# A change to a kernel

A Trainium2 kernel in raw Bass for eight cores. Each change is traced through the code before it is run; then its result is given, and at the end why.

## The inputs

From the reference program:

~~~python
kernel_name = 'mk_seq_postln_d1_jaxref_1024_1a40e1'
def setup_inputs(seed: int = 0):
    np.random.seed(seed)
    _w = jnp.asarray
    def _L0_attn_setup():
        import jax, jax.numpy as jnp
        import numpy as np
        import math
        B, N, E, D = (4, 8192, 1024, 64)
        key = jax.random.key(seed)
        kx, kq, kk, kv, ko = jax.random.split(key, 5)
        x = jax.random.normal(kx, (B, N, E), dtype=jnp.float32)
        wq = jnp.sign(jax.random.normal(kq, (D, E), dtype=jnp.float32)) / math.sqrt(E)
        wk = jnp.sign(jax.random.normal(kk, (D, E), dtype=jnp.float32)) / math.sqrt(E)
        wv = jnp.sign(jax.random.normal(kv, (D, E), dtype=jnp.float32)) / math.sqrt(E)
        wo = jnp.sign(jax.random.normal(ko, (E, D), dtype=jnp.float32)) / math.sqrt(D)
        return {'x': x, 'wq': wq, 'wk': wk, 'wv': wv, 'wo': wo}
    _L0_attn_in = _L0_attn_setup()
    def _L0_ffn_setup():
        import jax, jax.numpy as jnp
        import numpy as np
        D_IN, D_HID = (1024, 4096)
        def _ternary(key, shape):
            return jax.random.randint(key, shape, -1, 2).astype(jnp.float32)
        def _tlin(x, w, s):
            return jnp.einsum('bsi,oi->bso', x, w) * s
        key = jax.random.key(seed)
        ks = jax.random.split(key, 12)
        inv = lambda fan: 1.0 / np.sqrt(fan).astype(np.float32)
        return {'x': jax.random.normal(ks[0], (4, 2048, D_IN), dtype=jnp.float32), 'w1_w': _ternary(ks[1], (D_HID, D_IN)), 'w1_s': jax.random.uniform(ks[2], (D_HID,), dtype=jnp.float32) * inv(D_IN), 'w2_w': _ternary(ks[3], (D_HID, D_IN)), 'w2_s': jax.random.uniform(ks[4], (D_HID,), dtype=jnp.float32) * inv(D_IN), 'h1_w': _ternary(ks[5], (D_HID, D_HID)), 'h1_s': jax.random.uniform(ks[6], (D_HID,), dtype=jnp.float32) * inv(D_HID), 'h2_w': _ternary(ks[7], (D_HID, D_HID)), 'h2_s': jax.random.uniform(ks[8], (D_HID,), dtype=jnp.float32) * inv(D_HID), 'w3_w': _ternary(ks[9], (D_IN, D_HID)), 'w3_s': jax.random.uniform(ks[10], (D_IN,), dtype=jnp.float32) * inv(D_HID)}
    _L0_ffn_in = _L0_ffn_setup()
    _d = {
        "L0_attn_x": _L0_attn_in["x"],
        "L0_attn_wq": _L0_attn_in["wq"],
        "L0_attn_wk": _L0_attn_in["wk"],
        "L0_attn_wv": _L0_attn_in["wv"],
        "L0_attn_wo": _L0_attn_in["wo"],
        "L0_ffn_w1_w": _L0_ffn_in["w1_w"],
        "L0_ffn_w1_s": _L0_ffn_in["w1_s"],
        "L0_ffn_w2_w": _L0_ffn_in["w2_w"],
        "L0_ffn_w2_s": _L0_ffn_in["w2_s"],
        "L0_ffn_h1_w": _L0_ffn_in["h1_w"],
        "L0_ffn_h1_s": _L0_ffn_in["h1_s"],
        "L0_ffn_h2_w": _L0_ffn_in["h2_w"],
        "L0_ffn_h2_s": _L0_ffn_in["h2_s"],
        "L0_ffn_w3_w": _L0_ffn_in["w3_w"],
        "L0_ffn_w3_s": _L0_ffn_in["w3_s"],
    }
    _x0 = _d["L0_attn_x"]
    _d["L0_attn_x"] = jax.random.normal(jax.random.fold_in(jax.random.key(seed), 1), (1, 16384, 1024), dtype=_x0.dtype)
    del _x0
    return _d
~~~

## The kernel

This version passes the check below. Parts that the changes do not touch are left out, as marked.

~~~python
import math
import numpy as np
import concourse.bass as bass
import concourse.mybir as mybir
from concourse.bass_utils import run_bass_kernel_spmd
from contextlib import ExitStack
F32 = mybir.dt.float32
BF16 = mybir.dt.bfloat16
AF = mybir.ActivationFunctionType
ALU = mybir.AluOpType
NTOK = 16384
E = 1024
EC = E // 128
D = 64
H = 4096
HC = H // 128
OWN = 2048
NG = NTOK // 512
HALF = 1024
CH = 2048
NS = 2
# ... lines 22 to 28 stand in the diff
W3BEGIN = (3, 1, 2, 0)
# ... lines 30 to 42 stand in the diff
    def din(name, shape):
        return nc.dram_tensor(name, shape, F32, kind="ExternalInput").ap()
# ... lines 45 to 48 left out
    w12 = din("w12", [32, 128, CH])
    h1 = din("h1", [64, 128, CH])
    h2 = din("h2", [64, 128, CH])
    w3 = din("w3", [16, 128, CH])
    scv = din("scv", [128, 128])
    s3v = din("s3v", [128, E])
# ... lines 55 to 60 stand in the diff
        return EE(nc.sbuf_tensor(name, shape, dt))
    def sem(name):
        return EE(nc.semaphore(name))
    def sems(name, n):
        return [sem(f"{name}{i}") for i in range(n)]
    R0 = sb("R0", [128, 4 * 8192], BF16)
    R1 = sb("R1", [128, 2 * 8192], BF16)
    S = sb("S", [128, 40960], BF16)
    WST = sb("WST", [128, NS * CH], F32)
    WR = sb("WR", [128, 3 * UNIT], BF16)
    T3 = sb("T3", [128, 1536], F32)
    SC = sb("SC", [128, 128], F32)
# ... lines 73 to 80 left out
    RS = sb("RS", [128, 32], F32)
    NMR = sb("NMR", [128, 32], F32)
    P = [EE(nc.psum_tensor(f"P{i}", [128, 1024], F32)) for i in range(4)]
    R0F = R0[:].bitcast(F32)
    R1F = R1[:].bitcast(F32)
    SF = S[:].bitcast(F32)
# ... lines 87 to 104 left out
    X1T = R1[:, 0:8192]
# ... lines 106 to 110 left out
    def w3b(j):
        return S[:, j * CH:(j + 1) * CH]
    S3B = SF[:, 16384:17408]
    TS = T3[:, 0:1024]
# ... lines 115 to 117 left out
    T_22 = T3[:, 1024:1536]
# ... lines 119 to 122 left out
    def r0(hi, g, ic, n=1):
        q = (2 * hi + g) * 8192 + ic * 512
        return R0[:, q:q + 512 * n]
    def r1(hi, ic, n=1):
        return R1[:, hi * 8192 + ic * 512:hi * 8192 + (ic + n) * 512]
    def asum_at(u, f, i, n=1):
        o = u * 10240 + f * 2048 + i * 512
        return S[:, o:o + 512 * n]
# ... lines 131 to 138 left out
    s_xzl, s_xzs = sems("s_xzl", 3), sems("s_xzs", 3)
    s_x1ts, s_x1tl, s_x1c = sem("s_x1ts"), sem("s_x1tl"), sem("s_x1c")
    s_att, s_sum, s_mm2, s_sq, s_var, s_sd, s_rs, s_nmr, s_x1b, s_ln, s_tp, s_te = (
        sem("s_att"), sem("s_sum"), sem("s_mm2"), sem("s_sq"), sem("s_var"), sem("s_sd"),
        sem("s_rs"), sem("s_nmr"), sem("s_x1b"), sem("s_ln"), sem("s_tp"), sem("s_te"))
    s_lna, s_yl = sem("s_lna"), sem("s_yl")
    s_nmb, s_ssb = sem("s_nmb"), sem("s_ssb")
    s_tv = sem("s_tv")
    s_wl, s_cast = sems("s_wl", 4), sem("s_cast")
    s_m1, s_sil, s_hv = sem("s_m1"), sem("s_sil"), sem("s_hv")
    s_wc, s_wa, s_ws, s_sa = sem("s_wc"), sem("s_wa"), sem("s_ws"), sem("s_sa")
    s_un, s_pr = sem("s_un"), sem("s_pr")
    s_k1, s_k3, s_d1, s_d2, s_d3, s_d6, s_c, s_gel = (
# ... lines 152 to 171 stand in the diff
    def chunk_done(h, c):
        return c + 5 if h == 0 and c < 4 else 64 * h + 2 * c + 2
    def wait_unit(eng, h, n):
        pi, u = n // 4, n % 4
        if u == 3:
            eng.wait_ge(s_pr, 7 * (32 * h + pi + 1))
        else:
            eng.wait_ge(s_un, 3 * (32 * h + pi) + u + 1)
    with nc.Block() as block:
        @block.gpsimd
        def _(g):
            g.memset(CST[:], EPS).then_inc(s_eps, 1)
            g.memset(IDB[:], 0.0).then_inc(s_id, 1)
            g.wait_ge(s_id, 1)
# ... lines 186 to 191 stand in the diff
                if g >= 4:
                    s_.wait_ge(s_xc, g - 3)
                if g < NG - 1:
                    s_.dma_start(out=xst(g), in_=xg[g]).then_inc(s_xl[g % 4], 16)
                else:
                    for i in range(4):
# ... lines 198 to 219 stand in the diff
            load_x(0)
            s_.dma_start(out=WST[0:D, CH:CH + E], in_=wot).then_inc(s_wol, 16)
            for g in range(1, 4):
                load_x(g)
            s_.dma_start(out=SC[:], in_=scv).then_inc(s_scl, 16)
# ... lines 225 to 229 left out
            load_xnat(4)
            load_xnat(5)
# ... lines 232 to 239 stand in the diff
            for u in range(21, 24):
                s_.wait_ge(s_xzs[u % 3], 16 * (u // 3 + 1))
            s_.wait_ge(s_yl, 16)
        @block.tensor
        def _(t):
            def attn(k, dst):
                for e in range(2):
                    mm = t.matmul(dst[:, e * 512:(e + 1) * 512], qt(k),
# ... lines 248 to 271 left out
            def energy(g):
                t.wait_ge(s_kve, g + 1)
                for i in range(4):
                    mm = t.matmul(P[2][0:D, 0:D], kvb(g, i * 128 + 64, i * 128 + 128),
                                  kvb(g, i * 128, i * 128 + 64),
                                  start=(g == 0 and i == 0), stop=(g == NG - 1 and i == 3))
                mm.then_inc(s_en, 1)
            def keep_busy(n, dst=P[3][:, 512:1024]):
                for _ in range(n):
# ... lines 281 to 295 stand in the diff
                    if m == 4 and h == 0:
# ... lines 297 to 308 stand in the diff
                            t.wait_ge(s_sum, 5)
                            attn(6, P[0])
                        if w == 0 and h == 0 and (m == 2 or m == 3):
                            turn_first(2 * m)
                            turn_first(2 * m + 1)
                        if w == 0 and h == 0 and 8 <= m < 40:
                            k = 8 + (m - 8) // 4
                            if m % 4 == 0:
                                t.wait_ge(s_te, k - 2)
                                attn(k, P[3])
                            if m % 4 == 3:
                                turn(k)
                    mm.then_inc(s_m1, 1)
# ... lines 322 to 334 stand in the diff
                    if pi == 1:
                        t.wait_ge(s_hv, 64 * h + 64)
                    else:
                        t.wait_ge(s_gel, 4 * (Q - 1))
                elif j - 1 == J1:
# ... lines 340 to 350 left out
            def operand(st, f, ic):
                if f == -1:
                    return r1(0, ic) if st else r0(0, 0, ic)
                if f == -2:
                    return r1(1, ic) if st else r0(1, 1, ic)
                return asum_at(ic // 4, f, ic % 4)
            def hidden(h, st):
                for q in range(16):
# ... lines 359 to 374 stand in the diff
                            if u == 3:
                                mm.then_inc(s_pr, 1)
                        if u < 3:
                            mm.then_inc(s_un, 1)
            def last(h):
                def product(tile, ic, e):
                    return t.matmul(P[W3PAIR[tile % 4]][:, e * 512:(e + 1) * 512],
                                    r0(ic // 16, tile // 4, ic % 16)[:, (tile % 4) * 128:
                                                                     (tile % 4 + 1) * 128],
                                    w3b(ic // 2)[:, (ic % 2) * E + e * 512:
# ... lines 385 to 391 stand in the diff
                        t.wait_ge(s_k1, Q)
                    if tile == 1:
# ... lines 394 to 399 left out
                    for ic in range(4):
                        for e in range(2):
# ... lines 402 to 412 stand in the diff
                            mm = product(tile, ic, e)
                    mm.then_inc(s_w3, 1)
                for tile in range(4, 8):
                    t.wait_ge(s_sum, 16 + 8 * h + tile - 3)
                    if h == 1 and tile == 7:
                        for e in range(2):
                            for ic in range(HC):
                                mm = product(tile, ic, e)
# ... lines 421 to 481 left out
            for k in range(3, 6):
                t.wait_ge(s_sum, k - 2)
                attn(k, pair(k))
            keep_busy(14)
            for j in range(4):
# ... lines 487 to 492 stand in the diff
        @block.scalar
        def _(s):
            def square(k, z, dump):
                s.wait_ge(s_sum, k + 1)
                s.activation(dump, z, AF.Square, bias=0.0, scale=1.0,
                             accum_out=SSQ[:, k:k + 1]).then_inc(s_sq, 1)
            def root(k, n=1):
                s.wait_ge(s_var, (k + 4) // 4 if n == 4 else k - 5)
                s.activation(SD[:, k:k + n], VAR[:, k:k + n], AF.Sqrt, bias=CST[:, 0:1],
                             scale=1.0).then_inc(s_sd, 1)
# ... lines 503 to 540 left out
            def final_halves():
                k, u = 31, 23
                for e in range(2):
                    s.wait_ge(s_sum, k + 1 + e)
                    s.activation(x1b(e)[:, 0:512], xz(u)[:, e * 512:(e + 1) * 512], AF.Square,
                                 bias=0.0, scale=1.0,
# ... lines 547 to 549 left out
                s.activation(xz(u)[:, 512:1024], xz(u)[:, 512:1024], AF.Identity,
                             bias=NMR[:, k:k + 1], scale=RS[:, k:k + 1]).then_inc(s_lna, 1)
# ... lines 552 to 567 stand in the diff
                    if h == 0 and (m == 2 or m == 3):
                        put_first(2 * m)
                        put_first(2 * m + 1)
                    if h == 0 and 8 <= m < 40 and m % 4 == 3:
                        prep(8 + (m - 8) // 4)
# ... lines 573 to 581 stand in the diff
                        square(k, xz(k - 8), DUMP)
                        root(k)
                    if h == 0 and m % 4 == 1 and m // 4 < 8:
                        k = m // 4
                        s.wait_ge(s_sum, k + 1)
                        s.dma_start(out=x1s[k * 128:(k + 1) * 128, :],
# ... lines 588 to 594 stand in the diff
                s.activation(dst, b, AF.Gelu, bias=0.0,
                             scale=SC[:, 64 + 32 * st + oc:65 + 32 * st + oc]).then_inc(s_gel, 1)
            def hidden(h, st):
                if st == 0:
                    for u in range(8 * h + 5, 8 * h + 8):
                        s.wait_ge(s_xzs[u % 3], 16 * (u // 3 + 1))
                for q in range(16):
# ... lines 602 to 610 stand in the diff
                    if Q >= 1:
                        s.wait_ge(s_c, 4 * Q)
                    s.copy(T_S1, bank(pi, J1)).then_inc(s_k1, 1)
                    s.wait_ge(s_pr, 7 * Q + J3 + 1)
                    s.copy(T_S3, bank(pi, J3)).then_inc(s_k3, 1)
# ... lines 616 to 635 left out
            for gr in range(2):
# ... lines 637 to 641 left out
                s.activation(x1p(k), xnat(k), AF.Identity, bias=NMR[:, k:k + 1],
                             scale=RS[:, k:k + 1]).then_inc(s_x1c, 1)
# ... lines 644 to 647 left out
            load_xz(0)
# ... lines 649 to 654 stand in the diff
                s.dma_start(out=S3B, in_=s3v).then_inc(s_s3l, 16)
                load_xz(8 + 8 * h)
                load_xz(9 + 8 * h)
                for tile in range(8):
# ... lines 659 to 663 left out
                    if h == 0 and tile == 0:
                        s.wait_ge(s_x1ts, 16)
                        s.dma_start(out=X1T, in_=x1t).then_inc(s_x1tl, 16)
# ... lines 667 to 683 stand in the diff
                v.scalar_tensor_tensor(MM[:, k:k + n], NM[:, k:k + n], 1.0 / (E * E),
                                       NM[:, k:k + n], ALU.mult, ALU.mult).then_inc(s_mm2, 1)
                v.wait_ge(s_sq, k + n)
                v.wait_ge(s_mm2, i)
                v.scalar_tensor_tensor(VAR[:, k:k + n], SSQ[:, k:k + n], 1.0 / E,
                                       MM[:, k:k + n], ALU.mult,
                                       ALU.subtract).then_inc(s_var, 1)
# ... lines 691 to 734 left out
            def final_norm(h, tile):
                k = 16 + 8 * h + tile
                u = 8 + 8 * h + tile
                statistics(k, 1)
                factors(k, 1)
                v.tensor_scalar(xz(u), xz(u), RS[:, k:k + 1], NMR[:, k:k + 1], ALU.mult,
                                ALU.add).then_inc(s_ln, 1)
# ... lines 742 to 771 left out
            def total(out, a, b, op):
                return v.tensor_tensor(out, a, b, op)
            def sums(h, p):
                v.wait_ge(s_hv, 64 * h + max(4 * p + 4, 8 if h == 0 else 0))
                if h == 0 and p == 4:
                    v.wait_ge(s_xns, 64)
                if h == 0 and p == 8:
                    v.wait_ge(s_xns, 128)
                if h == 0 and p == 12:
                    v.wait_ge(s_x1ts, 16)
                a11, a12, a21, a22 = r0(0, 0, p), r0(0, 1, p), r0(1, 0, p), r0(1, 1, p)
                u, i = p // 4, p % 4
                total(asum_at(u, 0, i), a11, a22, ALU.add)
                total(asum_at(u, 1, i), a12, a22, ALU.subtract)
                total(asum_at(u, 2, i), a21, a11, ALU.subtract)
                total(asum_at(u, 3, i), a11, a12, ALU.add)
                total(asum_at(u, 4, i), a21, a22, ALU.add).then_inc(s_sa, 1)
            def sums4(h, u):
                wait_unit(v, h, 60 + u)
                v.wait_ge(s_gel, 4 * (32 * h + 4 * u + 4))
                a11, a12, a21, a22 = (r1(0, 4 * u, 4), r0(0, 1, 4 * u, 4), r0(1, 0, 4 * u, 4),
                                      r1(1, 4 * u, 4))
                total(asum_at(u, 0, 0, 4), a11, a22, ALU.add)
                total(asum_at(u, 1, 0, 4), a12, a22, ALU.subtract)
# ... lines 796 to 809 stand in the diff
                                      bank(pi, J7))
                v.wait_ge(s_k1, Q + 1)
                v.wait_ge(s_pr, 7 * Q + J2 + 1)
                if Q >= 1:
                    v.wait_ge(s_c, 4 * Q)
                total(T_22, T_S1, m2, ALU.subtract).then_inc(s_d1, 1)
# ... lines 816 to 823 left out
                v.wait_ge(s_pr, 7 * Q + J6 + 1)
                v.wait_ge(s_d2, Q + 1)
                total(m6, T_22, m6, ALU.add).then_inc(s_c, 1)
                v.wait_ge(s_pr, 7 * Q + J5 + 1)
                total(T_S1, T_S1, m5, ALU.subtract).then_inc(s_d6, 1)
                v.wait_ge(s_d6, Q + 1)
# ... lines 830 to 877 stand in the diff
            for g in range(NG):
# ... lines 879 to 908 left out
            add_first(6, P[0])
            add_first(7, P[1])
            statistics(4, 4)
            cast(0, 2)
            factors(4, 4)
# ... lines 914 to 924 stand in the diff
                    final_norm(h, tile)
                if h == 0:
                    for c in range(3):
                        cast(1, c)
# ... lines 929 to 933 left out
def kernel(**inputs):
    def arr(k):
        return np.asarray(inputs[k], dtype=np.float32)
    x = arr("L0_attn_x").reshape(NTOK, E)
    xg = np.ascontiguousarray(
        x.reshape(NG, 512, EC, 128).transpose(0, 3, 2, 1)).reshape(NG, 128, 4096)
    kqv = np.concatenate([arr("L0_attn_wk"), arr("L0_attn_wv"), arr("L0_attn_wq")], axis=0)
    kqv = kqv.reshape(192, EC, 128).transpose(2, 1, 0).reshape(128, EC * 192)
    def cols(k):
# ... lines 943 to 959 stand in the diff
            arr("L0_ffn_w3_w").reshape(E, 16, 2, 128).transpose(1, 3, 2, 0)).reshape(16, 128, CH),
        "scv": np.ascontiguousarray(np.concatenate(
            [cols("L0_ffn_w1_s"), cols("L0_ffn_w2_s"), cols("L0_ffn_h1_s"),
             cols("L0_ffn_h2_s")], axis=1)),
        "s3v": np.ascontiguousarray(np.broadcast_to(arr("L0_ffn_w3_s")[None, :], (128, E))),
# ... lines 965 to 977 left out
~~~

## The check

Each version is built for the chip and then run in the instruction-level simulator with its race detector on. The run must end, and the outputs must be finite and agree with the reference within bounds. A version can fail by a data race, a semaphore race, a deadlock, NaN or inf, wrong values, a read of memory that it has not written, or a refusal by the build. The simulator fills memory that was never written with NaN and refuses most reads of bytes that still belong to an earlier tile.

## Change 1, to the kernel above

~~~diff
--- before.py
+++ after.py
@@ -22,7 +22,6 @@
 NB = 5
 CTX_SCALE = math.sqrt(3.0 / D)
 EPS = 1e-5
-PER_HALF = 176
 FIRST = [(m % 4, m // 4) for m in range(8)]
 TURNS = (0, 3, 1, 2, 4, 7, 5, 6)
 W3PAIR = (2, 0, 1, 3)
@@ -30,13 +29,36 @@
 PRODUCTS = ((6, 0), (0, 1), (5, -1), (1, 2), (3, 3), (4, -2), (2, 4))
 J1, J3, J2, J4, J6, J5, J7 = range(7)
 UNIT = 7 * 512
-def slot_of(c):
-    j = c - 160
-    return c % 2 if j < 5 else (2, 3, 1, 0)[(j - 5) % 4]
-SLOT = [slot_of(n % PER_HALF) for n in range(2 * PER_HALF)]
+DIRECT = 3
+PREPARED = HC - DIRECT
+SEVEN = (J2, J3, J1, J4, J5, J6, J7)
+PAIR1 = (2, 0, 1, 2, 3, 0)
+def ring_of(h):
+    r = []
+    for n in range(128):
+        if h == 0 and n % 4 == 2 and 2 <= n // 4 < 2 + PREPARED:
+            r.append(("e", n // 4 - 2 + DIRECT))
+        r.append(("u", n))
+    return r
+RING = [ring_of(0), ring_of(1)]
+TURN = [{entry: r for r, entry in enumerate(RING[h])} for h in range(2)]
+CAST0 = (0, len(RING[0]))
+def staged_of(h):
+    a = [("a", c) for c in range(HC if h == 0 else DIRECT)]
+    return a + RING[h] + [("w", j) for j in range(16)]
+STAGED = [(h, kind, i) for h in range(2) for kind, i in staged_of(h)]
+AT = {entry: n for n, entry in enumerate(STAGED)}
+def slot_of(n):
+    h, kind, i = STAGED[n]
+    if kind == "w" and i >= 5:
+        return (2, 3, 1 - h, h)[(i - 5) % 4]
+    return (n - AT[h, "a", 0] + 1 - h) % 2
+SLOT = [slot_of(n) for n in range(len(STAGED))]
 BEFORE = [max([p for p in range(n) if SLOT[p] == SLOT[n]], default=-1)
-          for n in range(2 * PER_HALF)]
-LOADS = [SLOT[:n + 1].count(SLOT[n]) for n in range(2 * PER_HALF)]
+          for n in range(len(STAGED))]
+LOADS = [SLOT[:n + 1].count(SLOT[n]) for n in range(len(STAGED))]
+def cast_number(h, kind, i):
+    return 48 * h + i + 1 + ((HC, DIRECT)[h] if kind == "w" else 0)
 _CACHE = {}
 def build():
     nc = bass.Bass("TRN2", target_bir_lowering=False, dynamic_dma_scratch_size=2048)
@@ -55,6 +77,7 @@
     y = nc.dram_tensor("y", [OWN, E], F32, kind="ExternalOutput").ap()
     x1s = nc.dram_tensor("x1s", [OWN, E], F32).ap()
     x1t = nc.dram_tensor("x1t", [128, EC * HALF], BF16).ap()
+    w12p = nc.dram_tensor("w12p", [HC, 128, UNIT], BF16).ap()
     ctx = ExitStack()
     EE = ctx.enter_context
     def sb(name, shape, dt):
@@ -152,20 +175,48 @@
         sem("s_k1"), sem("s_k3"), sem("s_d1"), sem("s_d2"), sem("s_d3"), sem("s_d6"),
         sem("s_c"), sem("s_gel"))
     s_w3, s_s3 = sem("s_w3"), sem("s_s3")
+    s_sp, s_wp, s_fs = sem("s_sp"), sems("s_wp", 3), sem("s_fs")
+    s_q1, s_q2, s_q3, s_q4, s_q5, s_q6, s_q7 = (
+        sem("s_q1"), sem("s_q2"), sem("s_q3"), sem("s_q4"), sem("s_q5"), sem("s_q6"), sem("s_q7"))
+    s_sn1, s_sn2, s_sn3, s_t, s_v, s_c21, s_c12, s_c22, s_x, s_y, s_c11 = (
+        sem("s_sn1"), sem("s_sn2"), sem("s_sn3"), sem("s_t"), sem("s_v"), sem("s_c21"),
+        sem("s_c12"), sem("s_c22"), sem("s_x"), sem("s_y"), sem("s_c11"))
+    s_sl1, s_sl2 = sem("s_sl1"), sem("s_sl2")
     WRF = WR[:].bitcast(F32)
     def wst(n):
         i = SLOT[n]
         return WST[:, i * CH:(i + 1) * CH] if i < 2 else WRF[:, (i - 2) * CH:(i - 1) * CH]
-    def wr1(c):
-        return WR[:, ((c + 3) % NB) * CH:((c + 3) % NB + 1) * CH]
-    def wru(n, f, k=1):
-        return WR[:, (n % 3) * UNIT + f * 512:(n % 3) * UNIT + (f + k) * 512]
+    def wr1(h, c):
+        o = c * UNIT if h else ((c + 3) % NB) * CH
+        return WR[:, o:o + CH]
+    def wru(h, r, f, k=1):
+        o = (r + 2 * h) % 3 * UNIT + f * 512
+        return WR[:, o:o + k * 512]
+    def wrp(c, f, k=1):
+        return WR[:, (c % 3) * UNIT + f * 512:(c % 3) * UNIT + (f + k) * 512]
+    def x1f(f, i):
+        if f in (-1, 1):
+            return X1T[:, i * HALF + (512 if f == 1 else 0):i * HALF + (1024 if f == 1 else 512)]
+        if f in (-2, 2):
+            return X1T[:, (4 + i) * HALF + (512 if f == -2 else 0):
+                       (4 + i) * HALF + (1024 if f == -2 else 512)]
+        o = 8192 + {0: 1, 3: 2, 4: 0}[f] * 2048 + i * 512
+        return R1[:, o:o + 512]
+    def sbank(c, j):
+        b = (7 * (c - DIRECT) + SEVEN.index(j) + 3) % 8
+        return P[b // 2][:, (b % 2) * 512:(b % 2) * 512 + 512]
+    def sm1(k):
+        return R1F[:, 7168 + (k % 2) * 512:7168 + (k % 2) * 512 + 512]
+    def sm2(k):
+        return SF[:, 16384 + (k % 2) * 512:16384 + (k % 2) * 512 + 512]
+    def sm3(k):
+        return SF[:, 17408 + (k % 2) * 512:17408 + (k % 2) * 512 + 512]
     def stage1_part(h, m):
         return FIRST[m] if h == 0 and m < 8 else (m // 2, m % 2)
     def out_chunk(c):
         return c // 2 + 16 * (c % 2)
-    def pair(m):
-        return P[(m + 2) % 3]
+    def pair(m, h=0):
+        return P[PAIR1[m]] if h else P[(m + 2) % 3]
     def bank(pi, j):
         b = (7 * pi + j + 6) % 8
         return P[b // 2][:, (b % 2) * 512:(b % 2) * 512 + 512]
@@ -186,6 +237,23 @@
             g.affine_select(out=IDB[:], in_=IDB[:], compare_op=ALU.not_equal, fill=1.0,
                             base=0, pattern=[[-1, 128]],
                             channel_multiplier=1).then_inc(s_id, 1)
+            for c in range(DIRECT, HC):
+                k = c - DIRECT
+                g.wait_ge(s_sn2, k + 1)
+                g.wait_ge(s_sn3, k + 1)
+                if k >= 1:
+                    g.wait_ge(s_y, k)
+                g.tensor_tensor(T_22, sm3(k), sm2(k), ALU.subtract).then_inc(s_t, 1)
+                g.wait_ge(s_sn1, k + 1)
+                g.wait_ge(s_t, k + 1)
+                g.tensor_tensor(sm1(k), sm1(k), T_22, ALU.add).then_inc(s_v, 1)
+                g.wait_ge(s_c21, k + 1)
+                g.wait_ge(s_c12, k + 1)
+                g.wait_ge(s_v, k + 1)
+                g.tensor_tensor(T_22, sm2(k), sm3(k), ALU.subtract).then_inc(s_x, 1)
+                g.wait_ge(s_c22, k + 1)
+                g.wait_ge(s_x, k + 1)
+                g.tensor_tensor(sm1(k), sm1(k), T_22, ALU.add).then_inc(s_y, 1)
         @block.sync
         def _(s_):
             def load_x(g):
@@ -198,22 +266,32 @@
                         s_.dma_start(out=xst(g)[:, i * 1024:(i + 1) * 1024],
                                      in_=xg[g][:, i * 1024:(i + 1) * 1024]).then_inc(s_xe[i], 16)
             def load_chunk(n):
-                h, c = n // PER_HALF, n % PER_HALF
-                src = (w12[c] if c < 32 else h1[c - 32] if c < 96 else
-                       h2[c - 96] if c < 160 else w3[c - 160])
+                h, kind, i = STAGED[n]
+                src = (h1[i] if i < 64 else h2[i - 64]) if kind == "u" else \
+                    w3[i] if kind == "w" else w12[i]
                 if n < NS:
                     s_.wait_ge(s_kc, 2)
-                elif c == 165 or c == 166:
+                elif kind == "w" and (i == 5 or i == 6):
                     s_.wait_ge(s_pr, 224 * (h + 1))
                 else:
-                    ph, pc = BEFORE[n] // PER_HALF, BEFORE[n] % PER_HALF
-                    if pc < 32:
-                        s_.wait_ge(s_cast, 48 * ph + pc + 1)
-                    elif pc < 160:
-                        s_.wait_ge(s_wc, 128 * ph + pc - 31)
+                    ph, pk, p = STAGED[BEFORE[n]]
+                    if pk == "a" or pk == "w":
+                        s_.wait_ge(s_cast, cast_number(ph, pk, p))
                     else:
-                        s_.wait_ge(s_cast, 48 * ph + pc - 127)
+                        s_.wait_ge(s_wc, CAST0[ph] + TURN[ph][pk, p] + 1)
                 s_.dma_start(out=wst(n), in_=src).then_inc(s_wl[SLOT[n]], 16)
+            def store_prepared(c):
+                r = TURN[0]["e", c]
+                s_.wait_ge(s_ws, r + 1)
+                s_.dma_start(out=w12p[c], in_=wru(0, r, 0, 7)).then_inc(s_sp, 16)
+            def load_prepared(c):
+                if c < 2 * DIRECT:
+                    s_.wait_ge(s_m1, 64 + 2 * (c - DIRECT) + 2)
+                else:
+                    s_.wait_ge(s_q7, c - 2 * DIRECT + 1)
+                if c == DIRECT:
+                    s_.wait_ge(s_sp, 16 * PREPARED)
+                s_.dma_start(out=wrp(c, 0, 7), in_=w12p[c]).then_inc(s_wp[c % 3], 16)
             def load_xnat(t):
                 s_.dma_start(out=xnat(t), in_=xn[t * 128:(t + 1) * 128, :]).then_inc(s_xn[t], 16)
             s_.dma_start(out=WST[:, 0:1536], in_=kqv).then_inc(s_kql, 16)
@@ -232,8 +310,13 @@
             load_chunk(1)
             load_xnat(6)
             load_xnat(7)
-            for n in range(NS, 2 * PER_HALF):
+            for n in range(NS, len(STAGED)):
+                if STAGED[n] == (1, "u", 0):
+                    for c in range(DIRECT, HC):
+                        load_prepared(c)
                 load_chunk(n)
+                if STAGED[n - 2][1] == "e":
+                    store_prepared(STAGED[n - 2][2])
             s_.wait_ge(s_ln, 16)
             s_.dma_start(out=y[OWN - 128:OWN, 0:512],
                          in_=xz(23)[:, 0:512]).then_inc(s_xzs[2], 16)
@@ -281,15 +364,17 @@
                     t.matmul(dst, KQVB[:, 0:128], KQVB[:, 512:1024],
                              start=True, stop=True)
             def stage1(h):
-                for m in range(64):
+                for m in range((64, 2 * DIRECT)[h]):
                     c, g = stage1_part(h, m)
                     M = 64 * h + m
                     if g == 0:
                         t.wait_ge(s_cast, 48 * h + c + 1)
-                    if m >= 3:
+                    if m < 3:
+                        t.wait_ge(s_sum, ((4, 7, 8), (21, 22, 23))[h][m])
+                    elif h == 1 and m == 4:
+                        t.wait_ge(s_sum, 24)
+                    else:
                         t.wait_ge(s_hv, M - 2)
-                    else:
-                        t.wait_ge(s_sum, ((4, 7, 8), (21, 22, 23))[h][m])
                     if m == 0 and h == 0:
                         t.wait_ge(s_te, 2)
                         t.wait_ge(s_tv, 2)
@@ -297,12 +382,13 @@
                         t.wait_ge(s_te, 6)
                     if m == 0 and h == 1:
                         t.wait_ge(s_x1tl, 16)
-                    W = wr1(c)
-                    ps = pair(m)
+                    W = wr1(h, c)
+                    ps = pair(m, h)
                     for w in range(2):
                         for e in range(EC):
+                            b = ((0, 2), (3, 1))[w][e // 4]
                             mm = t.matmul(ps[:, w * 512:(w + 1) * 512],
-                                          W[:, w * 1024 + e * 128:w * 1024 + (e + 1) * 128],
+                                          W[:, b * 512 + e % 4 * 128:b * 512 + e % 4 * 128 + 128],
                                           X1T[:, e * HALF + g * 512:e * HALF + g * 512 + 512],
                                           start=(e == 0), stop=(e == EC - 1))
                         if w == 0 and h == 0 and m == 0:
@@ -322,13 +408,66 @@
                     if h == 0 and m == 0:
                         t.wait_ge(s_sum, 6)
                         attn(7, P[1])
+            def seven():
+                def product(c, j):
+                    b, f = PRODUCTS[j]
+                    for i in range(4):
+                        mm = t.matmul(sbank(c, j), wrp(c, b)[:, i * 128:(i + 1) * 128],
+                                      x1f(f, i), start=(i == 0), stop=(i == 3))
+                    return mm
+                for c in range(DIRECT, HC):
+                    k = c - DIRECT
+                    t.wait_ge(s_wp[c % 3], 16 * (c // 3))
+                    if k == 0:
+                        t.wait_ge(s_hv, 64 + 3)
+                    elif k >= 2:
+                        t.wait_ge(s_sl1, k - 1)
+                    product(c, J2).then_inc(s_q2, 1)
+                    if k == 0:
+                        t.wait_ge(s_hv, 64 + 4)
+                        t.wait_ge(s_fs, 4)
+                    else:
+                        t.wait_ge(s_sn2, k)
+                    product(c, J3).then_inc(s_q3, 1)
+                    if k >= 1:
+                        t.wait_ge(s_sn3, k)
+                    product(c, J1).then_inc(s_q1, 1)
+                    if k == 0:
+                        t.wait_ge(s_hv, 64 + 5)
+                        t.wait_ge(s_fs, 5)
+                    else:
+                        t.wait_ge(s_sn1, k)
+                    product(c, J4).then_inc(s_q4, 1)
+                    if k >= 1:
+                        t.wait_ge(s_c21, k)
+                    product(c, J5).then_inc(s_q5, 1)
+                    if k == 0:
+                        t.wait_ge(s_hv, 64 + 6)
+                    else:
+                        t.wait_ge(s_c12, k)
+                    product(c, J6).then_inc(s_q6, 1)
+                    if k >= 1:
+                        t.wait_ge(s_hv, 64 + 2 * c - 1)
+                    product(c, J7).then_inc(s_q7, 1)
             def wait_bank(h, pi, j):
                 Q = 32 * h + pi
-                if pi == 0 and j < 2:
-                    if h == 0:
-                        t.wait_ge(s_te, 14)
+                if pi == 0 and h == 1:
+                    if j == 0:
+                        t.wait_ge(s_sl1, PREPARED - 1)
+                    elif j == 1:
+                        t.wait_ge(s_sn2, PREPARED)
+                    elif j == 2:
+                        t.wait_ge(s_sn3, PREPARED)
+                    elif j == 3:
+                        t.wait_ge(s_sn1, PREPARED)
+                    elif j == 4:
+                        t.wait_ge(s_c21, PREPARED)
+                    elif j == 5:
+                        t.wait_ge(s_c12, PREPARED)
                     else:
-                        t.wait_ge(s_sum, 24)
+                        t.wait_ge(s_hv, 64 + 63)
+                elif pi == 0 and j < 2:
+                    t.wait_ge(s_te, 14)
                 elif pi == 0:
                     t.wait_ge(s_hv, 64 * h + (62, 62, 63, 63, 64)[j - 2])
                 elif j == 0:
@@ -359,16 +498,18 @@
                     pi = 16 * st + q
                     for u in range(4):
                         n = 4 * pi + u
-                        t.wait_ge(s_ws, 128 * h + n + 1)
+                        r = TURN[h]["u", n]
+                        t.wait_ge(s_ws, CAST0[h] + r + 1)
                         if q == 0:
-                            t.wait_ge(s_sa, 20 * h + (17 + u if st else 4 * u + 4))
+                            t.wait_ge(s_sa, 21 * h + (17 + u if st else 4 * u + 4)
+                                      - (h if st == 0 and u < 3 else 0))
                         for j in range(7):
                             b, f = PRODUCTS[j]
                             if u == 0:
                                 wait_bank(h, pi, j)
                             for i in range(4):
                                 mm = t.matmul(bank(pi, j),
-                                              wru(n, b)[:, i * 128:(i + 1) * 128],
+                                              wru(h, r, b)[:, i * 128:(i + 1) * 128],
                                               operand(st, f, 4 * u + i),
                                               start=(u == 0 and i == 0),
                                               stop=(u == 3 and i == 3))
@@ -385,7 +526,7 @@
                                                  (ic % 2) * E + e * 512 + 512],
                                     start=(ic == 0), stop=(ic == HC - 1))
                 Q = 32 * (h + 1)
-                t.wait_ge(s_cast, 48 * h + 34)
+                t.wait_ge(s_cast, cast_number(h, "w", 1))
                 for tile in W3BEGIN:
                     if tile == 3:
                         t.wait_ge(s_gel, 4 * Q - 4)
@@ -402,11 +543,11 @@
                             product(tile, ic, e)
                 for ic in range(4, 28):
                     if ic % 2 == 0:
-                        t.wait_ge(s_cast, 48 * h + 32 + ic // 2 + 1)
+                        t.wait_ge(s_cast, cast_number(h, "w", ic // 2))
                     for tile in range(4):
                         for e in range(2):
                             product(tile, ic, e)
-                t.wait_ge(s_cast, 48 * h + 48)
+                t.wait_ge(s_cast, cast_number(h, "w", 15))
                 for tile in range(4):
                     for ic in range(28, HC):
                         for e in range(2):
@@ -487,6 +628,8 @@
                 turn_first(j)
             for h in range(2):
                 stage1(h)
+                if h == 1:
+                    seven()
                 hidden(h, 0)
                 hidden(h, 1)
                 last(h)
@@ -552,16 +695,23 @@
                 s.wait_ge(s_lna, 1)
                 s.dma_start(out=y[(u - 8) * 128:(u - 7) * 128, 512:1024],
                             in_=xz(u)[:, 512:1024]).then_inc(s_yl, 16)
-            def cast_unit(h, n):
-                c = PER_HALF * h + 32 + n
-                s.wait_ge(s_wl[SLOT[c]], 16 * LOADS[c])
-                if n >= 3:
-                    wait_unit(s, h, n - 3)
+            def cast_unit(h, r):
+                kind, i = RING[h][r]
+                n = AT[h, kind, i]
+                s.wait_ge(s_wl[SLOT[n]], 16 * LOADS[n])
+                if r >= 3:
+                    pk, p = RING[h][r - 3]
+                    if pk == "u":
+                        wait_unit(s, h, p)
+                    else:
+                        s.wait_ge(s_sp, 16 * (p - DIRECT + 1))
+                elif h == 0:
+                    s.wait_ge(s_m1, chunk_done(h, (28, 30, 31)[r]))
                 else:
-                    s.wait_ge(s_m1, chunk_done(h, (28, 30, 31)[n]))
-                s.copy(wru(n, 0, 4), wst(c)).then_inc(s_wc, 1)
+                    s.wait_ge(s_q7, PREPARED - 2 + r)
+                s.copy(wru(h, r, 0, 4), wst(n)).then_inc(s_wc, 1)
             def stage1(h):
-                for m in range(64):
+                for m in range((64, 2 * DIRECT)[h]):
                     c, g = stage1_part(h, m)
                     oc = out_chunk(c)
                     M = 64 * h + m
@@ -573,9 +723,9 @@
                     s.wait_ge(s_m1, M + 1)
                     if M >= 2:
                         s.wait_ge(s_hv, M - 1)
-                    s.activation(TS[:, (m % 2) * 512:(m % 2 + 1) * 512], pair(m)[:, 0:512],
+                    s.activation(TS[:, (m % 2) * 512:(m % 2 + 1) * 512], pair(m, h)[:, 0:512],
                                  AF.Silu, bias=0.0, scale=SC[:, oc:oc + 1]).then_inc(s_sil, 1)
-                    if h == 1 and m == 3:
+                    if h == 1 and m == 1:
                         final(0, 7)
                     if h == 0 and 8 <= m < 40 and m % 4 == 0:
                         k = 8 + (m - 8) // 4
@@ -588,7 +738,37 @@
                                     in_=xnat(k)).then_inc(s_xns, 16)
                     if m == 61:
                         cast_unit(h, 0)
-                cast_unit(h, 1)
+                if h == 0:
+                    cast_unit(h, 1)
+            def seven():
+                def silu11(c):
+                    k = c - DIRECT
+                    oc = out_chunk(c)
+                    s.wait_ge(s_c11, k + 1)
+                    s.wait_ge(s_hv, 64 + 2 * c)
+                    s.activation(TS[:, 0:512], sbank(c, J7), AF.Silu, bias=0.0,
+                                 scale=SC[:, oc:oc + 1]).then_inc(s_sl1, 1)
+                for c in range(DIRECT, HC):
+                    k = c - DIRECT
+                    oc = out_chunk(c)
+                    s.wait_ge(s_q2, k + 1)
+                    s.wait_ge(s_hv, 64 + 2 * c - 2)
+                    s.copy(sm2(k), sbank(c, J2)).then_inc(s_sn2, 1)
+                    s.wait_ge(s_q3, k + 1)
+                    if k >= 2:
+                        s.wait_ge(s_sl2, k - 1)
+                    s.copy(sm3(k), sbank(c, J3)).then_inc(s_sn3, 1)
+                    s.wait_ge(s_q1, k + 1)
+                    s.copy(sm1(k), sbank(c, J1)).then_inc(s_sn1, 1)
+                    if k >= 1:
+                        silu11(c - 1)
+                    if c >= HC - 2:
+                        cast_unit(1, c - HC + 2)
+                    s.wait_ge(s_c12, k + 1)
+                    s.wait_ge(s_hv, 64 + 2 * c - 1)
+                    s.activation(TS[:, 512:1024], sm3(k), AF.Silu, bias=0.0,
+                                 scale=SC[:, oc:oc + 1]).then_inc(s_sl2, 1)
+                silu11(HC - 1)
             def gelu(h, st, q, half, dst, b, i):
                 s.wait_ge(s_c, 4 * (32 * h + 16 * st + q) + i)
                 oc = 16 * half + q
@@ -602,9 +782,12 @@
                     pi = 16 * st + q
                     Q = 32 * h + pi
                     for u in range(4):
-                        n = 4 * pi + u
-                        if n + 2 < 128:
-                            cast_unit(h, n + 2)
+                        n = 4 * pi + u + 2
+                        if n < 128:
+                            r = TURN[h]["u", n]
+                            if RING[h][r - 1][0] == "e":
+                                cast_unit(h, r - 1)
+                            cast_unit(h, r)
                     s.wait_ge(s_pr, 7 * Q + J1 + 1)
                     if pi == 0:
                         s.wait_ge(s_hv, 64 * (h + 1))
@@ -649,6 +832,8 @@
             load_xz(1)
             for h in range(2):
                 stage1(h)
+                if h == 1:
+                    seven()
                 hidden(h, 0)
                 hidden(h, 1)
                 s.wait_ge(s_pr, 224 * (h + 1))
@@ -667,17 +852,18 @@
         @block.vector
         def _(v):
             def cast(h, c):
-                n = PER_HALF * h + c
+                n = AT[h, "a", c]
                 v.wait_ge(s_wl[SLOT[n]], 16 * LOADS[n])
-                if c >= 160:
-                    wait_unit(v, h, 124 + (c - 160) // 5)
-                    v.tensor_copy(w3b(c - 160), wst(n)).then_inc(s_cast, 1)
-                    return
                 if c >= NB:
                     v.wait_ge(s_m1, chunk_done(h, c - NB))
                 elif h == 1:
                     v.wait_ge(s_pr, 224)
-                v.tensor_copy(wr1(c), wst(n)).then_inc(s_cast, 1)
+                v.tensor_copy(wr1(h, c), wst(n)).then_inc(s_cast, 1)
+            def cast_w3(h, j):
+                n = AT[h, "w", j]
+                v.wait_ge(s_wl[SLOT[n]], 16 * LOADS[n])
+                wait_unit(v, h, 124 + j // 5)
+                v.tensor_copy(w3b(j), wst(n)).then_inc(s_cast, 1)
             def statistics(k, n):
                 i = k // 4 + 1 if n == 4 else k - 5
                 v.wait_ge(s_sum, k + n)
@@ -796,14 +982,14 @@
                 total(asum_at(u, 2, 0, 4), a21, a11, ALU.subtract)
                 total(asum_at(u, 3, 0, 4), a11, a12, ALU.add)
                 total(asum_at(u, 4, 0, 4), a21, a22, ALU.add).then_inc(s_sa, 1)
-            def weight_sums(h, n):
-                N = 128 * h + n + 1
+            def weight_sums(h, r):
+                N = CAST0[h] + r + 1
                 v.wait_ge(s_wc, N)
-                total(wru(n, 4, 2), wru(n, 0, 2), wru(n, 2, 2), ALU.add).then_inc(s_wa, 1)
-                total(wru(n, 6), wru(n, 0), wru(n, 1), ALU.add)
+                total(wru(h, r, 4, 2), wru(h, r, 0, 2), wru(h, r, 2, 2), ALU.add).then_inc(s_wa, 1)
+                total(wru(h, r, 6), wru(h, r, 0), wru(h, r, 1), ALU.add)
                 v.wait_ge(s_wa, N)
-                total(wru(n, 2), wru(n, 2), wru(n, 1), ALU.subtract)
-                total(wru(n, 3), wru(n, 3), wru(n, 0), ALU.subtract).then_inc(s_ws, 1)
+                total(wru(h, r, 2), wru(h, r, 2), wru(h, r, 1), ALU.subtract)
+                total(wru(h, r, 3), wru(h, r, 3), wru(h, r, 0), ALU.subtract).then_inc(s_ws, 1)
             def combine(h, pi):
                 Q = 32 * h + pi
                 m2, m4, m5, m6, m7 = (bank(pi, J2), bank(pi, J4), bank(pi, J5), bank(pi, J6),
@@ -830,48 +1016,135 @@
                 total(m5, T_S3, m5, ALU.add).then_inc(s_c, 1)
                 v.wait_ge(s_pr, 7 * Q + J7 + 1)
                 total(m7, T_S1, m7, ALU.add).then_inc(s_c, 1)
-            def stage1(h):
+            def gate(m, h):
+                c, g = stage1_part(h, m)
+                oc = out_chunk(c)
+                v.wait_ge(s_sil, 64 * h + m + 1)
+                v.scalar_tensor_tensor(
+                    r0(oc // 16, g, oc % 16), pair(m, h)[:, 512:1024], SC[:, 32 + oc:33 + oc],
+                    TS[:, (m % 2) * 512:(m % 2 + 1) * 512], ALU.mult,
+                    ALU.mult).then_inc(s_hv, 1)
+            def stage1_first():
                 for m in range(64):
-                    c, g = stage1_part(h, m)
-                    oc = out_chunk(c)
-                    M = 64 * h + m
-                    v.wait_ge(s_sil, M + 1)
-                    v.scalar_tensor_tensor(
-                        r0(oc // 16, g, oc % 16), pair(m)[:, 512:1024], SC[:, 32 + oc:33 + oc],
-                        TS[:, (m % 2) * 512:(m % 2 + 1) * 512], ALU.mult,
-                        ALU.mult).then_inc(s_hv, 1)
-                    if h == 1 and m == 3:
-                        final_norm(0, 7)
-                    if h == 0 and m < 8:
+                    c, g = stage1_part(0, m)
+                    gate(m, 0)
+                    if m < 8:
                         if m == 0 or m >= 4 and m < 7:
                             cast(0, 3 if m == 0 else m)
                     elif g == 0 and c + 3 < 32:
-                        cast(h, c + 3)
-                    if h == 0 and 8 <= m < 40 and m % 4 == 0:
+                        cast(0, c + 3)
+                    if 8 <= m < 40 and m % 4 == 0:
                         prep(8 + (m - 8) // 4)
                     if m == 9:
-                        sums(h, 0)
+                        sums(0, 0)
                     if m % 4 == 1 and m >= 9:
-                        sums(h, m // 4 - 1)
+                        sums(0, m // 4 - 1)
                     if m == 61:
-                        weight_sums(h, 0)
-                weight_sums(h, 1)
-                sums(h, 15)
+                        weight_sums(0, 0)
+                weight_sums(0, 1)
+                sums(0, 15)
+            def x1_sums(f):
+                if f == 0 or f == 3:
+                    v.wait_ge(s_x1tl, 16)
+                    v.wait_ge(s_xzs[1 if f == 0 else 2], 80)
+                elif f == 4:
+                    v.wait_ge(s_xzs[0], 96)
+                else:
+                    v.wait_ge(s_m1, 64 + 2 * DIRECT)
+                for i in range(4):
+                    a, b, op = {0: (-1, -2, ALU.add), 1: (1, -2, ALU.subtract),
+                                2: (2, -1, ALU.subtract), 3: (-1, 1, ALU.add),
+                                4: (2, -2, ALU.add)}[f]
+                    last = total(x1f(f, i), x1f(a, i), x1f(b, i), op)
+                last.then_inc(s_fs, 1)
+            def sums_second(p):
+                v.wait_ge(s_hv, 64 + 4 * p + 4)
+                a11, a12, a21, a22 = r0(0, 0, p), r0(0, 1, p), r0(1, 0, p), r0(1, 1, p)
+                u, i = p // 4, p % 4
+                total(asum_at(u, 0, i), a11, a22, ALU.add)
+                if u < 3:
+                    total(asum_at(u, 1, i), a12, a22, ALU.subtract)
+                    total(asum_at(u, 2, i), a21, a11, ALU.subtract)
+                total(asum_at(u, 3, i), a11, a12, ALU.add)
+                total(asum_at(u, 4, i), a21, a22, ALU.add).then_inc(s_sa, 1)
+            def sums_left():
+                a11, a12, a21, a22 = (r0(0, 0, 12, 4), r0(0, 1, 12, 4), r0(1, 0, 12, 4),
+                                      r0(1, 1, 12, 4))
+                v.wait_ge(s_y, PREPARED)
+                v.wait_ge(s_sl2, PREPARED)
+                total(asum_at(3, 1, 0, 4), a12, a22, ALU.subtract)
+                total(asum_at(3, 2, 0, 4), a21, a11, ALU.subtract).then_inc(s_sa, 1)
+            def stage1_second():
+                for m in range(2 * DIRECT - 1):
+                    gate(m, 1)
+                    if m == 1:
+                        final_norm(0, 7)
+                    if m >= 2:
+                        x1_sums((0, 3, 4)[m - 2])
+                x1_sums(1)
+                x1_sums(2)
+                gate(2 * DIRECT - 1, 1)
+            def seven():
+                def c11(c):
+                    k = c - DIRECT
+                    v.wait_ge(s_q7, k + 1)
+                    v.wait_ge(s_y, k + 1)
+                    total(sbank(c, J7), sm1(k), sbank(c, J7), ALU.add).then_inc(s_c11, 1)
+                def gate11(c):
+                    k = c - DIRECT
+                    oc = out_chunk(c)
+                    v.wait_ge(s_sl1, k + 1)
+                    v.wait_ge(s_c21, k + 1)
+                    v.scalar_tensor_tensor(
+                        r0(oc // 16, 0, oc % 16), sm2(k), SC[:, 32 + oc:33 + oc],
+                        TS[:, 0:512], ALU.mult, ALU.mult).then_inc(s_hv, 1)
+                for c in range(DIRECT, HC):
+                    k = c - DIRECT
+                    oc = out_chunk(c)
+                    if c == HC - 1:
+                        weight_sums(1, 0)
+                    if k >= 1:
+                        c11(c - 1)
+                    v.wait_ge(s_q4, k + 1)
+                    v.wait_ge(s_t, k + 1)
+                    total(sm2(k), sm2(k), sbank(c, J4), ALU.add).then_inc(s_c21, 1)
+                    if k >= 1:
+                        gate11(c - 1)
+                    v.wait_ge(s_q5, k + 1)
+                    total(sm3(k), sm3(k), sbank(c, J5), ALU.add).then_inc(s_c12, 1)
+                    v.wait_ge(s_q6, k + 1)
+                    v.wait_ge(s_v, k + 1)
+                    total(sbank(c, J6), sm1(k), sbank(c, J6), ALU.add).then_inc(s_c22, 1)
+                    if c == DIRECT or c % 2 == 0:
+                        sums_second(0 if c == DIRECT else c // 2 - 1)
+                    v.wait_ge(s_sl2, k + 1)
+                    v.wait_ge(s_c22, k + 1)
+                    v.scalar_tensor_tensor(
+                        r0(oc // 16, 1, oc % 16), sbank(c, J6), SC[:, 32 + oc:33 + oc],
+                        TS[:, 512:1024], ALU.mult, ALU.mult).then_inc(s_hv, 1)
+                c11(HC - 1)
+                weight_sums(1, 1)
+                gate11(HC - 1)
+                sums_second(15)
+                sums_left()
             def hidden(h, st):
                 for q in range(16):
                     for u in range(4):
-                        n = 64 * st + 4 * q + u
+                        n = 64 * st + 4 * q + u + 2
                         if st == 1 and q == 0 and u < 2:
                             sums4(h, u + 2)
-                        if n + 2 < 128:
-                            weight_sums(h, n + 2)
+                        if n < 128:
+                            r = TURN[h]["u", n]
+                            if RING[h][r - 1][0] == "e":
+                                weight_sums(h, r - 1)
+                            weight_sums(h, r)
                         if st == 0 and q == 15 and (u == 1 or u == 2):
                             sums4(h, u - 1)
                         if st == 1 and q == 15 and u == 2:
-                            cast(h, 160)
-                            cast(h, 161)
+                            cast_w3(h, 0)
+                            cast_w3(h, 1)
                         if st == 1 and q == 15 and u == 3:
-                            cast(h, 162)
+                            cast_w3(h, 2)
                     combine(h, 16 * st + q)
             v.wait_ge(s_kql, 16)
             v.tensor_copy(KQVB, WST[:, 0:1536]).then_inc(s_kc, 1)
@@ -914,11 +1187,15 @@
             for k in range(4, 7):
                 apply_first(k)
             for h in range(2):
-                stage1(h)
+                if h == 0:
+                    stage1_first()
+                else:
+                    stage1_second()
+                    seven()
                 hidden(h, 0)
                 hidden(h, 1)
                 for j in range(3, 16):
-                    cast(h, 160 + j)
+                    cast_w3(h, j)
                 v.wait_ge(s_s3l, 16 * (h + 1))
                 for tile in range(7):
                     final_sum(h, tile)
@@ -943,17 +1220,18 @@
         return arr(k).reshape(-1, 128).T
     def stage1_chunks(k):
         a = arr(k).reshape(2, 16, 128, EC, 128).transpose(1, 0, 4, 3, 2)
-        return a.reshape(HC, 128, 1024)
+        return a.reshape(HC, 128, 2, 512)
     def hidden_units(k):
         a = arr(k).reshape(2, 16, 128, 2, 4, 4, 128).transpose(1, 4, 6, 0, 3, 5, 2)
         a = np.stack([a[:, :, :, 0, 0], a[:, :, :, 1, 1], a[:, :, :, 0, 1], a[:, :, :, 1, 0]],
                      axis=3)
         return np.ascontiguousarray(a).reshape(64, 128, CH)
+    w1, w2 = stage1_chunks("L0_ffn_w1_w"), stage1_chunks("L0_ffn_w2_w")
+    w12 = np.concatenate([w1[:, :, 0], w2[:, :, 1], w1[:, :, 1], w2[:, :, 0]], axis=2)
     base = {
         "kqv": np.ascontiguousarray(kqv),
         "wot": np.ascontiguousarray(arr("L0_attn_wo").T),
-        "w12": np.ascontiguousarray(np.concatenate(
-            [stage1_chunks("L0_ffn_w1_w"), stage1_chunks("L0_ffn_w2_w")], axis=2)),
+        "w12": w12,
         "h1": hidden_units("L0_ffn_h1_w"),
         "h2": hidden_units("L0_ffn_h2_w"),
         "w3": np.ascontiguousarray(
~~~

### Trace

**Step 1. Hunks.**
- Constants: `PER_HALF` gives way to `RING`, `STAGED`, `AT`, `SLOT` and `cast_number`.
- DRAM `w12p` [32,128,3584] BF16; 25 semaphores; `wr1`, `wru`, `wrp`, `x1f`, `sbank`, `sm1..3`, `PAIR1`.
- Pool: four ops per chunk on `T_22` and `sm1..3`.
- Sync: staging list, `store_prepared`, `load_prepared`.
- Tensor: h=1 stage 1 runs 6 direct parts, then `seven()`; new `wait_bank`, `s_sa` and cast counts.
- Scalar: `cast_unit(h, r)`, `seven`. Vector: `cast_w3`, `x1_sums`, `sums_second`, `sums_left`, `seven`.
- Host: `w12` block order.

**Step 2. Are the weight blocks and algebra right?** `w12` is [w1 E0, w2 E1, w1 E1, w2 E0], that is A11, A22, A12, A21. The direct path picks `((0, 2), (3, 1))[w][e // 4]`: w1 takes 0, 2 and w2 takes 3, 1, correct. `weight_sums` makes b4=A11+A12, b5=A22+A21, b6=A11+A22, b2=A12-A22, b3=A21-A11. In `x1f`, -1 is B11, -2 is B22, 1 sits on B12 and 2 on B21. Sums 0, 3, 4 run before the in-place 1 and 2, so they read raw data. Pool forms J1+J3-J2, Vector adds J6 for C22, Pool adds C21-C12 giving J1+J4-J5, and J7 completes C11. C21=J2+J4 and C12=J3+J5. The gates are silu(C11)·C21 and silu(C12)·C22. Algebra holds.

**Step 3. Staging slots.** h=0: a0 slot 1, a1 slot 0, both behind `s_kc` 2. w0 is entry 189, slot 0; w4 slot 0; w7 slot 1, w8 slot 0, w15 slot 1. h=1: a0 slot 0 (before it w12), a1 slot 1 (w15), a2 slot 0, u0 slot 1; w4 slot 1, w7 slot 0. Reuse waits on `cast_number` or `CAST0 + TURN + 1`, with CAST0 = (0, 157). Cast totals are 48 in h=0; w0 of h=1 is 52 = 48+3+1. They match.

**Step 4. Do stores sharing `s_sp` overlap?** Chunk 3 enters at ring 10, chunk 4 at ring 15. Store 4 needs `s_ws` 16, so cast 15, which Scalar issues after cast 13, and cast 13 waits `s_sp` 16. Store 3 is therefore complete before store 4 starts. Sync waits for the sum of ring r only after loading r+2, and load r+2 needs only cast r. No cycle. All 29 stores are covered by `s_sp` 464 before the first read of `w12p`.

**Step 5. Can the extra ring entries stall hidden?** At pi=2, e10 waits for unit 7, u10 at ring 11 waits for unit 8, u11 for unit 9, u12 for the store, u13 for unit 10. Tensor has those weights: units 8, 9 were summed at pi=1, and 10 just before. At pi=15, u62 waits unit 60, u65 unit 62. At pi=16, u66 waits unit 64, which needs `s_sa` 17, supplied at pi=15, before this wait. It runs on.

**Step 6. WR in h=1.** `wr1(1,c)` starts at 0, 3584, 7168. `load_prepared(3,4,5)` waits `s_m1` 66, 68, 70, the ends of those chunks; Vector read the w3 staging bytes there before its casts. Load 6 waits `s_q7` 1, product chunk 3 in the same slot. `s_wp[1]` reaches 160 for chunk 31, ten loads. Hidden ring 0 uses slot 2 after `s_q7` 27 (chunk 29), ring 1 slot 0 after 28 (chunk 30), ring 2 slot 1 after 29. Each is the exact last user.

**Step 7. PSUM.** Direct pairs are P2, P0, P1, P2, P3, P0; the first four distinct uses wait `s_sum` 21, 22, 23, 24, matching `W3PAIR` for tiles 4 to 7. m=3 waits hv 65, m=5 hv 67. Seven, k=0: banks 3,4,5,6,7,0,1, waits hv 67, 68, 69, 70. k=1: banks 2,3,4,5,6,7,0; bank 3 waits sn2, 4 sn3, 5 sn1, 6 c21, 7 c12, 0 hv 71, which is chunk 3's first gate. k=2: bank 1 waits `s_sl1` 1. k=28: banks 7,0,1,2,3,4,5, k=27's J7 in 6. Hidden needs 6,7,0,1,2,3,4 and waits sl1 28, sn2, sn3, sn1, c21, c12, hv 127. pi=1 starts in bank 5 behind hv 128. All ownerships line up.

**Step 8. SBUF temporaries.** `sm1` is R1 14336..16384; the f sums fill 8192..14336. Their waits on `s_xzs` 80, 80, 96 equal 5, 5, 6 stores for u up to 15; the address of `xz` is left out. `sm2` and `sm3` cover S 32768..36864, exactly asum(3,1) and asum(3,2), deferred by `u < 3`. S3B shares `sm2`, but the first copy waits hv 68, after `final_norm(0, 7)` at m=1. Reuse of `sm2(k)` waits hv 64+2c-2, the gate11 of chunk c-2, itself behind c11 and `s_y`, so Pool's reads are over too. `sm3` also waits sl2 k-1.

**Step 9. Is TS free at c=3?** silu of `sm3(0)` writes TS[512:1024] with hv 69, while m=5's gate, hv 70, reads it. The suspicion is real from that count alone. However, Scalar first waits `s_c12` 1, posted by a Vector op behind that gate; the Trainium skill's page "TensorE: Matmul & The Clock Gate" calls the ScalarE and VectorE queues strict FIFO. In addition c12 waits `s_q5` and c21 waits `s_t`, and Tensor's J4 waits `s_fs` 5. The gate precedes. For silu11, hv 64+2c is gate11 of c-1, and 70 at c=3.

**Step 10. Deadlock inside seven?** For c=4: PE J2 free, J3 on sn2 1, J4 on sn1 1; Scalar's copy waits hv 70; silu11(3) waits c11(3), needing q7 1 and y 1; y waits c22 1 from Vector's trip 3. Vector then c21(4) on q4 2, gate11(3) on sl1 1, c12, c22, sums_second(1) on hv 72 = gate11(3). Then sl2 2 waits hv 71. Every wait points backward. At c=31 `weight_sums(1, 0)` needs the cast from Scalar's trip 30, needing q7 27 and a load behind q7 26. Fine.

**Step 11. Operands and remaining counts.** Pool touches only SBUF. Each new Vector op has one PSUM input and FP32 PSUM output. Pool's dependent ops wait on `s_t`, `s_v` and `s_x`, as the GPSIMD page's warning about its unsynchronised cores demands. `s_sa`: h=0 gives 20; h=1 needs 24, 28, 32 for u<3, 37 for u=3 with `sums_left` the 37th, then 38..41. They agree. `sums_left` waits y 29 and sl2 29 before overwriting. The full semaphore list is left out, so its total cannot be formed; 25 more against the 256 on the core, of which some are reserved, looks modest.

**Step 12. Weighing.** No fault follows from the printed lines. Rounding of the BF16 input sums adds some error, of the kind hidden already has. The riskiest access is Scalar's write of TS[512:1024] at c=3, closed by `s.wait_ge(s_c12, k + 1)`; next is `sm2` over S3B, closed by the hv 68 wait. The forecast is a pass, with residual risk in left-out addresses.

Verdict before the run: it passes the check (chance of passing: 80 in 100).

### Result

The version passed the check. It also gave the right result on a Trainium2 chip.

## Why change 1 passed

A near version failed with a data race:

~~~text
RaceCondition: Single-core race (core 0)
READ(R1) without proper synchronization with prior op WRITE(R1) which is DVE instruction #1283, but this READ is only synchronized with DVE instructions through #1273.
Prior Instruction I-19313 : DVE TensorTensor out=[dt.bfloat16@R1_set+4096:[[16384, 128], [1, 512]]] in=[dt.bfloat16@R1_set+4096:[[16384, 128], [1, 512]], dt.bfloat16@R1_set:[[16384, 128], [1, 512]]] op=AluOpType.subtract 
Current Instruction I-19320 : DVE TensorTensor out=[dt.bfloat16@R1_set+8192:[[16384, 128], [1, 512]]] in=[dt.bfloat16@R1_set+4096:[[16384, 128], [1, 512]], dt.bfloat16@R1_set+4608:[[16384, 128], [1, 512]]] op=AluOpType.add 
~~~

From that version to this one:

~~~diff
--- before.py
+++ after.py
@@ -426,5 +426,5 @@
                     if k == 0:
                         t.wait_ge(s_hv, 64 + 4)
-                        t.wait_ge(s_fs, 3)
+                        t.wait_ge(s_fs, 4)
                     else:
                         t.wait_ge(s_sn2, k)
@@ -435,5 +435,5 @@
                     if k == 0:
                         t.wait_ge(s_hv, 64 + 5)
-                        t.wait_ge(s_fs, 4)
+                        t.wait_ge(s_fs, 5)
                     else:
                         t.wait_ge(s_sn1, k)
@@ -447,7 +447,5 @@
                         t.wait_ge(s_c12, k)
                     product(c, J6).then_inc(s_q6, 1)
-                    if k == 0:
-                        t.wait_ge(s_fs, 5)
-                    else:
+                    if k >= 1:
                         t.wait_ge(s_hv, 64 + 2 * c - 1)
                     product(c, J7).then_inc(s_q7, 1)
@@ -1082,10 +1080,9 @@
                     if m == 1:
                         final_norm(0, 7)
-                    if m == 2 or m == 3:
-                        x1_sums(0 if m == 2 else 3)
+                    if m >= 2:
+                        x1_sums((0, 3, 4)[m - 2])
                 x1_sums(1)
                 x1_sums(2)
                 gate(2 * DIRECT - 1, 1)
-                x1_sums(4)
             def seven():
                 def c11(c):
~~~

The tightest place is the order of the five B-operand sums. `x1f` puts B21 at `X1T[:, (4 + i) * HALF ...]`, and `x1_sums(2)` overwrites it in place with B21−B11. Sum 4 must be B21+B22 from the raw block. `x1_sums((0, 3, 4)[m - 2])` forms it at m=4, before `x1_sums(1)` and `x1_sums(2)`. Sums 0 and 3 also read raw blocks first.

The signal order is then 0, 3, 4, 1, 2. J3 multiplies sum 1 and waits `s_fs` 4; J4 multiplies sum 2 and waits 5. Those waits also cover sums 0, 3 and 4 for J1, J6 and J7.

The near version called `x1_sums(4)` after the last gate. Its message fits exactly: DVE instruction #1283 writes R1+4096 from R1+4096 and R1+0, which is sum 2 at i=0. The current one writes R1+8192 from R1+4096 and R1+4608, which is sum 4 at i=0. No semaphore wait covers that read after write on one engine; the VectorE page says its DRAIN does not make this safe. By the code, even an ordered read would give B21−B11+B22, a wrong operand for J7; those values were not run to a comparison.

The trace in hindsight. The forecast was right. Step 2 decided it: "Sums 0, 3, 4 run before the in-place 1 and 2, so they read raw data". It did not recount `s_fs`; the waits 4 and 5 are the positions of sums 1 and 2.

Step 11 is false in "Each new Vector op has one PSUM input and FP32 PSUM output". The true fact is at most one: `x1_sums`, `sums_second`, `sums_left` and the chunk's `gate11` have none, and c21 and c12 write SBUF. The legality result stands. Its reason for the Pool waits is also off: the GPSIMD page's warning is about an op that reads partitions a different core wrote, and as far as the printed code shows these ops use the same partitions from the same start, so each core reads its own results. The waits on `s_t`, `s_v` and `s_x` are there, but that warning does not demand them.

Step 9's conclusion holds by the Vector queue order and the `s_c12` wait alone. The waits it adds do not order the gate: `s_fs` 5 is posted by `x1_sums(2)`, which the code issues before `gate(2 * DIRECT - 1, 1)`.

Step 8 rested on the left-out address of `xz`, and step 11's semaphore total on a left-out list. The passing run settles both.

To carry over. When a change forms sums of operand blocks partly in place, list for each sum the raw blocks it reads, place every such read before the overwrite, and recount the shared semaphore's wait values in the new order.
